# A change to a kernel

A Trainium2 kernel in raw Bass. Each change is traced through the code before it is run; then its result is given, and at the end why.

## The inputs

From the reference program:

~~~python
kernel_name = 'mk_flamingo_gated_d1_seqx_r8_e16fd3'
~~~

The reference program's inputs, by name, type and shape:

~~~text
x: float32 [32, 64, 128]
ctx_1024: float32 [32, 64, 128]
g_xattn: float32 [1]
g_ffn: float32 [1]
L0_xattn_w_q: float32 [128, 128]
L0_xattn_w_k: float32 [128, 128]
L0_xattn_w_v: float32 [128, 128]
L0_xattn_w_o: float32 [128, 128]
L0_ffn_Wr: float32 [128, 8]
L0_ffn_Wg: float32 [8, 128, 64]
L0_ffn_Wu: float32 [8, 128, 64]
L0_ffn_Wd: float32 [8, 64, 128]
L0_ffn_Sg: float32 [128, 128]
L0_ffn_Su: float32 [128, 128]
L0_ffn_Sd: float32 [128, 128]
L0_ffn_expert_bias: float32 [8]
~~~

## The kernel

This version passes the check below.

~~~python
from contextlib import ExitStack
import concourse.bass as bass
from concourse import mybir
F32 = mybir.dt.float32
F32R = mybir.dt.float32r
U32 = mybir.dt.uint32
ALU = mybir.AluOpType
ACT = mybir.ActivationFunctionType
AX = mybir.AxisListType
P = 128
SEQ = 64
SEQS = P // SEQ
HEADS, HD = 16, 8
PAIRS = HEADS // 2
QUADS = 4
SCALE = HD ** -0.5
EPS = 1e-5
EXPERTS, FE, FS = 8, 64, 128
F0 = 6 * FE
F1 = 2 * FE + FS
FALL = F0 + F1
CHUNKS = FALL // P
C_ID, C_MASK, C_IOTA, C_ONES, C_END = 0, 128, 132, 140, 204
A_Q, A_K, A_V, A_O, A_END = 0, 128, 256, 384, 512
E_G0, E_U0, E_R = 0, F0, 2 * F0
E_G1 = E_R + EXPERTS
E_U1 = E_G1 + F1
E_D = E_U1 + F1
E_END = E_D + CHUNKS * P
def block_kernel(nc, x, ctxT, gates, consts, w_attn, w_ffn, expert_bias, out):
    n_tiles = x.shape[0] // P
    x_tiles = x.rearrange("(t p) d -> p t d", p=P)
    out_tiles = out.rearrange("(t p) d -> t p d", p=P)
    last = n_tiles - 1
    with ExitStack() as stack:
        def sbuf(name, shape, dt=F32):
            return stack.enter_context(nc.sbuf_tensor(name, shape, dt))
        def sem(name):
            return stack.enter_context(nc.semaphore(name))
        cst = sbuf("cst", [P, C_END])
        wa = sbuf("wa", [P, A_END])
        we = sbuf("we", [P, E_END])
        we_hi = sbuf("we_hi", [P, E_D], F32R)
        we_lo = sbuf("we_lo", [P, E_D], F32R)
        bias = sbuf("bias", [P, EXPERTS])
        g_in = sbuf("g_in", [P, 2])
        g_tanh = sbuf("g_tanh", [P, 2])
        pows = sbuf("pows", [P, 3])
        ident = cst[:, C_ID:C_ID + P]
        head_mask = cst[:, C_MASK:C_MASK + 4]
        iota = cst[:, C_IOTA:C_IOTA + EXPERTS]
        x_all = sbuf("x_all", [P, n_tiles, P])
        ctx = sbuf("ctx", [P, 2, P])
        st1 = sbuf("st1", [P, 6])
        mv1 = sbuf("mv1", [P, 2])
        ve1 = sbuf("ve1", [P, 1])
        rstd1 = sbuf("rstd1", [P, 1])
        xln = sbuf("xln", [P, 2, P])
        xlnT = sbuf("xlnT", [P, P])
        qT = sbuf("qT", [P, 2, P])
        kT = sbuf("kT", [P, P])
        km = sbuf("km", [P, 2, SEQS, 4, SEQ])
        vx = sbuf("vx", [P, 2, SEQS * QUADS, 2, 48])
        row_max = sbuf("row_max", [P, HEADS])
        probs = sbuf("probs", [P, 2, HEADS, SEQ])
        pT = sbuf("pT", [P, PAIRS, P])
        rden = sbuf("rden", [P, P])
        oT = sbuf("oT", [P, P])
        x1 = sbuf("x1", [P, 2, P])
        st2 = sbuf("st2", [P, 6])
        mv2 = sbuf("mv2", [P, 2])
        ve2 = sbuf("ve2", [P, 1])
        rstd2 = sbuf("rstd2", [P, 1])
        x2ln = sbuf("x2ln", [P, P])
        x2h = sbuf("x2h", [P, P], F32R)
        x2l = sbuf("x2l", [P, P], F32R)
        logits = sbuf("logits", [P, EXPERTS])
        top = sbuf("top", [P, 8])
        top_at = sbuf("top_at", [P, 8], U32)
        top_atf = sbuf("top_atf", [P, 8])
        e21 = sbuf("e21", [P, 1])
        den2 = sbuf("den2", [P, 1])
        half_p = sbuf("half_p", [P, 2])
        pick = sbuf("pick", [P, 2, EXPERTS])
        rw = sbuf("rw", [P, EXPERTS + FS // FE])
        th = sbuf("th", [P, FALL])
        sg = sbuf("sg", [P, FALL])
        hu = sbuf("hu", [P, FALL])
        hw = sbuf("hw", [P, FALL])
        hT = sbuf("hT", [P, CHUNKS, P])
        outb = sbuf("outb", [P, 2, P])
        def bank(name):
            return stack.enter_context(nc.psum_tensor(name, [P, 512], F32))
        ps_s = stack.enter_context(nc.psum_tensor("ps_s", [P, HEADS, SEQ], F32))
        ps_t = [bank("ps_t0"), bank("ps_t1")]
        ps_g, ps_u, ps_qkv, ps_o = bank("ps_g"), bank("ps_u"), bank("ps_qkv"), bank("ps_o")
        Q, K, V, XT = (ps_qkv[:, P * i:P * (i + 1)] for i in range(4))
        Y2 = XT
        O, _, Y1, X2T = (ps_o[:, P * i:P * (i + 1)] for i in range(4))
        D = ps_t[0][:, 0:P]
        consts_in, attn_in, x_in, x_rest_in = sem("consts_in"), sem("attn_in"), sem("x_in"), sem("x_rest_in")
        ffn_in, small_in = sem("ffn_in"), sem("small_in")
        ctx_in = [sem("ctx_in0"), sem("ctx_in1")]
        stored = [sem("stored0"), sem("stored1")]
        we_hi_ready, we_lo_ready = sem("we_hi_ready"), sem("we_lo_ready")
        pows_ready, vx_zeroed, rw_half, gates_ready = sem("pows_ready"), sem("vx_zeroed"), sem("rw_half"), sem("gates_ready")
        st1_done, mv1_ready, rstd1_ready, ve1_done, xln_ready = sem("st1_done"), sem("mv1_ready"), sem("rstd1_ready"), sem("ve1_done"), sem("xln_ready")
        xT_ready, xlnT_ready, qkv_ready = sem("xT_ready"), sem("xlnT_ready"), sem("qkv_ready")
        kT_ready, qT_ready, vx_ready, km_ready = sem("kT_ready"), sem("qT_ready"), sem("vx_ready"), sem("km_ready")
        s_half_done, scores_ready, max_done = sem("s_half_done"), sem("scores_ready"), sem("max_done")
        shifted = [sem("shifted0"), sem("shifted1")]
        probs_ready = [sem("probs_ready0"), sem("probs_ready1")]
        pT_ready = [sem("pT_ready0"), sem("pT_ready1")]
        pT_copied = [sem("pT_copied0"), sem("pT_copied1")]
        den_ready, pv_ready, rden_done, oT_ready, y1_ready = sem("den_ready"), sem("pv_ready"), sem("rden_done"), sem("oT_ready"), sem("y1_ready")
        x1_done, st2_done, mv2_ready, ve2_done, rstd2_ready = sem("x1_done"), sem("st2_done"), sem("mv2_ready"), sem("ve2_done"), sem("rstd2_ready")
        x2ln_ready, x2T_ready, x2h_ready, x2l_ready = sem("x2ln_ready"), sem("x2T_ready"), sem("x2h_ready"), sem("x2l_ready")
        gu_ready = [sem("gu_ready0"), sem("gu_ready1")]
        th_ready = [sem("th_ready0"), sem("th_ready1")]
        sg_done = [sem("sg_done0"), sem("sg_done1")]
        hu_ready = [sem("hu_ready0"), sem("hu_ready1")]
        hw_ready = [sem("hw_ready0"), sem("hw_ready1")]
        logits_done, top_done, top_ready, e21_ready = sem("logits_done"), sem("top_done"), sem("top_ready"), sem("e21_ready")
        den2_done, p1_done, p2_done = sem("den2_done"), sem("p1_done"), sem("p2_done")
        picked, rw_done = sem("picked"), sem("rw_done")
        hT_ready = [sem("hT_ready0"), sem("hT_ready1")]
        hT_copied = [sem("hT_copied0"), sem("hT_copied1")]
        y2_ready, out_ready = sem("y2_ready"), sem("out_ready")
        block = stack.enter_context(nc.Block())
        def wait(eng, semaphore, value):
            if isinstance(value, int) and value <= 0:
                return
            eng.wait_ge(semaphore, value)
        def wait_apart(eng, semaphore, value, settled):
            if not isinstance(value, int):
                eng.wait_ge(settled, 1)
            wait(eng, semaphore, value)
        def run_steps(eng, step):
            for s in range(-2, 2):
                step(s, s % 2, s)
            with eng.Fori(2, last - 2, 2) as s:
                step(s, 0, 2)
                step(s + 1, 1, 3)
            for s in range(last - 1, last + 3):
                step(s, s % 2, s)
        def exists(t):
            return 0 <= t <= last
        part = [slice(0, F0), slice(F0, FALL)]
        g_cols = [slice(E_G0, E_G0 + F0), slice(E_G1, E_G1 + F1)]
        u_cols = [slice(E_U0, E_U0 + F0 + EXPERTS), slice(E_U1, E_U1 + F1)]
        width = [F0, F1]
        def v_window(slot, b, pair):
            c = pair % 2
            return vx[:, slot, QUADS * b + pair // 2, :, :].rearrange("p c w -> p (c w)")[:, 32 * c:32 * c + 32]
        @block.sync
        def _(sp):
            sp.dma_start(x_all[:, 0:2, :], x_tiles[:, 0:2, :]).then_inc(x_in, 16)
            sp.dma_start(cst[:], consts).then_inc(consts_in, 16)
            sp.dma_start(wa[:], w_attn).then_inc(attn_in, 16)
            sp.dma_start(x_all[:, 2:, :], x_tiles[:, 2:, :]).then_inc(x_rest_in, 16)
            def step(s, slot, k):
                n, q = s + 1, s - 2
                if exists(k + 1):
                    if k + 1 >= 2:
                        wait(sp, qkv_ready, n - 1)
                    sp.dma_start(ctx[:, 1 - slot, :], ctxT[:, bass.ds(n * P, P)]).then_inc(ctx_in[1 - slot], 16)
                if exists(k - 2):
                    wait(sp, out_ready, q + 1)
                    sp.dma_start(out_tiles[bass.ds(q, 1), :, :].rearrange("o p d -> p (o d)"),
                                 outb[:, slot, :]).then_inc(stored[slot], 16)
            run_steps(sp, step)
            sp.wait_ge(stored[0], 16 * ((n_tiles + 1) // 2))
            sp.wait_ge(stored[1], 16 * (n_tiles // 2))
        @block.scalar
        def _(act):
            act.dma_start(g_in[:], gates.partition_broadcast(P)).then_inc(small_in, 16)
            act.dma_start(bias[:], expert_bias.partition_broadcast(P)).then_inc(small_in, 16)
            act.dma_start(we[:], w_ffn).then_inc(ffn_in, 16)
            act.wait_ge(small_in, 32)
            act.activation(g_tanh[:], g_in[:], ACT.Tanh).then_inc(gates_ready, 1)
            act.wait_ge(vx_zeroed, 1)
            def step(s, slot, k):
                m, n, a, p, q = s + 2, s + 1, s, s - 1, s - 2
                hT_parts = ((0, range(3)), (1, range(3, CHUNKS)))
                def copy_hT(f, chunks):
                    wait(act, hT_ready[f], q + 1)
                    act.copy(hT[:, chunks[0]:chunks[-1] + 1, :],
                             ps_t[f][:, 0:len(chunks) * P].rearrange("p (c t) -> p c t", t=P)).then_inc(hT_copied[f], 1)
                def copy_pT(c):
                    wait(act, pT_ready[c], a + 1)
                    act.copy(pT[:, 4 * c:4 * c + 4, :], ps_t[c][:].rearrange("p (c t) -> p c t", t=P)).then_inc(pT_copied[c], 1)
                if exists(k + 1):
                    wait(act, qkv_ready, n + 1)
                    wait(act, km_ready, n)
                    act.copy(kT[:], K).then_inc(kT_ready, 1)
                    act.copy(qT[:, 1 - slot, :], Q).then_inc(qT_ready, 1)
                if exists(k - 2):
                    copy_hT(*hT_parts[0])
                if exists(k + 1):
                    for h2 in range(2):
                        rows = slice(SEQ * h2, SEQ * (h2 + 1))
                        v_copy = act.copy(vx[rows, 1 - slot, :, :, HD * h2:HD * (h2 + 1)],
                                          V[rows, :].rearrange("p (bg c d) -> p bg c d", c=2, d=HD))
                    v_copy.then_inc(vx_ready, 1)
                if exists(k - 2):
                    copy_hT(*hT_parts[1])
                if exists(k - 1):
                    wait(act, x2T_ready, p + 1)
                    act.copy(x2h[:], X2T).then_inc(x2h_ready, 1)
                if exists(k):
                    for c in range(2):
                        wait(act, shifted[c], a + 1)
                        half = probs[:, slot, 8 * c:8 * c + 8, :]
                        act.activation(half, half, ACT.Exp, scale=SCALE).then_inc(probs_ready[c], 1)
                if exists(k - 1):
                    wait(act, gu_ready[0], p + 1)
                    act.activation(th[:, part[0]], ps_g[:, 0:F0], ACT.Tanh, scale=0.5).then_inc(th_ready[0], 1)
                if exists(k):
                    copy_pT(0)
                    copy_pT(1)
                if exists(k - 1):
                    wait(act, top_ready, p + 1)
                    act.activation(e21[:], top[:, 0:1], ACT.Exp, bias=top[:, 1:2], scale=-1.0).then_inc(e21_ready, 1)
                    wait(act, gu_ready[1], p + 1)
                    act.activation(th[:, part[1]], ps_g[:, 0:F1], ACT.Tanh, scale=0.5).then_inc(th_ready[1], 1)
                if exists(k + 2):
                    wait(act, xT_ready, m + 1)
                    act.copy(xlnT[:], XT).then_inc(xlnT_ready, 1)
            run_steps(act, step)
        @block.gpsimd
        def _(pool):
            pool.memset(pows[:, 0:1], -0.5)
            pool.memset(pows[:, 2:3], EPS)
            pool.memset(pows[:, 1:2], -1.0).then_inc(pows_ready, 1)
            pool.memset(rw[:], 0.5).then_inc(rw_half, 1)
            pool.wait_ge(pows_ready, 1)
            pool.wait_ge(rw_half, 1)
            pool.wait_ge(consts_in, 16)
            def inverse_root(t, mv, ve, rstd, mv_ready, ve_done, rstd_ready):
                wait(pool, mv_ready, t + 1)
                pool.tensor_tensor(ve[:], mv[:, 1:2], pows[:, 2:3], ALU.add).then_inc(ve_done, 1)
                wait(pool, ve_done, t + 1)
                pool.tensor_tensor(rstd[:], ve[:], pows[:, 0:1], ALU.pow).then_inc(rstd_ready, 1)
            def step(s, slot, k):
                m, n, p = s + 2, s + 1, s - 1
                if exists(k - 1):
                    inverse_root(p, mv2, ve2, rstd2, mv2_ready, ve2_done, rstd2_ready)
                if exists(k + 2):
                    inverse_root(m, mv1, ve1, rstd1, mv1_ready, ve1_done, rstd1_ready)
                if exists(k + 1):
                    wait(pool, kT_ready, n + 1)
                    keys = kT[:].rearrange("p (b o k) -> p b o k", b=SEQS, o=1).broadcast_to([P, SEQS, 4, SEQ])
                    mask = head_mask.rearrange("p (o j u) -> p o j u", o=1, u=1).broadcast_to([P, SEQS, 4, SEQ])
                    pool.tensor_tensor(km[:, 1 - slot, :, :, :], keys, mask, ALU.mult).then_inc(km_ready, 1)
                if exists(k - 1):
                    wait_apart(pool, top_ready, p + 1, pows_ready)
                    pool.tensor_copy(top_atf[:], top_at[:])
                    wait_apart(pool, e21_ready, p + 1, pows_ready)
                    pool.tensor_scalar(den2[:], e21[:], 2.0, 2.0, ALU.mult, ALU.add).then_inc(den2_done, 1)
                    wait(pool, den2_done, p + 1)
                    pool.tensor_tensor(half_p[:, 0:1], den2[:], pows[:, 1:2], ALU.pow).then_inc(p1_done, 1)
                    wait(pool, p1_done, p + 1)
                    pool.tensor_tensor(half_p[:, 1:2], e21[:], half_p[:, 0:1], ALU.mult).then_inc(p2_done, 1)
                    wait_apart(pool, p2_done, p + 1, pows_ready)
                    for i in range(2):
                        pick_i = pool.tensor_scalar(pick[:, i, :], iota, top_atf[:, i:i + 1], half_p[:, i:i + 1],
                                                    ALU.is_equal, ALU.mult)
                    pick_i.then_inc(picked, 1)
                    wait(pool, picked, p + 1)
                    pool.tensor_tensor(rw[:, 0:EXPERTS], pick[:, 0, :], pick[:, 1, :], ALU.add).then_inc(rw_done, 1)
                    wait(pool, rw_done, p + 1)
                    for f in range(2):
                        wait(pool, hu_ready[f], p + 1)
                        e0, e1 = part[f].start // FE, part[f].stop // FE
                        pool.tensor_tensor(hw[:, part[f]].rearrange("p (e f) -> p e f", f=FE),
                                           hu[:, part[f]].rearrange("p (e f) -> p e f", f=FE),
                                           rw[:, e0:e1].rearrange("p (e o) -> p e o", o=1).broadcast_to([P, e1 - e0, FE]),
                                           ALU.mult).then_inc(hw_ready[f], 1)
            run_steps(pool, step)
        @block.vector
        def _(dve):
            dve.memset(vx[:], 0.0).then_inc(vx_zeroed, 1)
            dve.wait_ge(x_in, 16)
            dve.wait_ge(gates_ready, 1)
            def gated_part(f, p):
                dve.scalar_tensor_tensor(sg[:, part[f]], th[:, part[f]], 1.0, ps_g[:, 0:width[f]], ALU.add, ALU.mult) \
                   .then_inc(sg_done[f], 1)
            def up_part(f, p):
                wait(dve, sg_done[f], p + 1)
                dve.tensor_tensor(hu[:, part[f]], sg[:, part[f]], ps_u[:, 0:width[f]], ALU.mult).then_inc(hu_ready[f], 1)
            def step(s, slot, k):
                m, a, p, q = s + 2, s, s - 1, s - 2
                if exists(k + 2):
                    if k == 0:
                        dve.wait_ge(x_rest_in, 16)
                    x_m = x_all[:, bass.ds(m, 1), :].rearrange("p o d -> p (o d)")
                    dve.bn_stats(st1[:], x_m).then_inc(st1_done, 1)
                if exists(k - 1):
                    wait(dve, y1_ready, p + 1)
                    dve.scalar_tensor_tensor(x1[:, 1 - slot, :], Y1, g_tanh[:, 0:1],
                                             x_all[:, bass.ds(p, 1), :].rearrange("p o d -> p (o d)"),
                                             ALU.mult, ALU.add).then_inc(x1_done, 1)
                    wait(dve, x1_done, p + 1)
                    dve.bn_stats(st2[:], x1[:, 1 - slot, :]).then_inc(st2_done, 1)
                    wait_apart(dve, st2_done, p + 1, gates_ready)
                    dve.bn_aggr(mv2[:], st2[:]).then_inc(mv2_ready, 1)
                if exists(k + 2):
                    if not exists(k - 1):
                        dve.wait_ge(st1_done, k + 3)
                    dve.bn_aggr(mv1[:], st1[:]).then_inc(mv1_ready, 1)
                if exists(k):
                    wait(dve, scores_ready, a + 1)
                    dve.tensor_reduce(row_max[:], ps_s[:], AX.X, ALU.max).then_inc(max_done, 1)
                if exists(k - 1):
                    wait(dve, rstd2_ready, p + 1)
                    dve.tensor_scalar(x2ln[:], x1[:, 1 - slot, :], mv2[:, 0:1], rstd2[:, 0:1], ALU.subtract, ALU.mult) \
                       .then_inc(x2ln_ready, 1)
                def shift(c):
                    heads = slice(8 * c, 8 * c + 8)
                    dve.tensor_tensor(probs[:, slot, heads, :], ps_s[:, heads, :],
                                      row_max[:, heads].rearrange("p (h o) -> p h o", o=1).broadcast_to([P, 8, SEQ]),
                                      ALU.subtract).then_inc(shifted[c], 1)
                if exists(k):
                    wait(dve, max_done, a + 1)
                    shift(0)
                if exists(k - 1):
                    wait(dve, x2h_ready, p + 1)
                    dve.tensor_tensor(x2l[:], X2T, x2h[:].bitcast(F32), ALU.subtract).then_inc(x2l_ready, 1)
                if exists(k):
                    shift(1)
                if exists(k - 2):
                    wait(dve, y2_ready, q + 1)
                    if k - 2 >= 2:
                        wait(dve, stored[slot], (q - (k % 2)) * 8)
                    dve.scalar_tensor_tensor(outb[:, slot, :], Y2, g_tanh[:, 1:2], x1[:, slot, :],
                                             ALU.mult, ALU.add).then_inc(out_ready, 1)
                if exists(k + 2):
                    wait(dve, rstd1_ready, m + 1)
                    dve.tensor_scalar(xln[:, slot, :], x_m, mv1[:, 0:1], rstd1[:, 0:1], ALU.subtract, ALU.mult) \
                       .then_inc(xln_ready, 1)
                if exists(k - 1):
                    if k == 1:
                        dve.wait_ge(small_in, 32)
                    wait(dve, th_ready[0], p + 1)
                    dve.tensor_tensor(logits[:], ps_u[:, F0:F0 + EXPERTS], bias[:], ALU.add).then_inc(logits_done, 1)
                    gated_part(0, p)
                    wait_apart(dve, logits_done, p + 1, gates_ready)
                    dve.max(top[:], logits[:]).then_inc(top_done, 1)
                    up_part(0, p)
                    wait_apart(dve, top_done, p + 1, gates_ready)
                    dve.max_index(top_at[:], top[:], logits[:]).then_inc(top_ready, 1)
                if exists(k):
                    wait(dve, den_ready, a + 1)
                    dve.reciprocal(rden[:], D).then_inc(rden_done, 1)
                    wait(dve, pv_ready, a + 1)
                    wait(dve, rden_done, a + 1)
                    dve.tensor_tensor(oT[:], O, rden[:], ALU.mult).then_inc(oT_ready, 1)
                if exists(k - 1):
                    wait(dve, th_ready[1], p + 1)
                    gated_part(1, p)
                    up_part(1, p)
                if k == -1:
                    dve.wait_ge(ffn_in, 16)
                    dve.tensor_copy(we_hi[:], we[:, 0:E_D]).then_inc(we_hi_ready, 1)
                    dve.wait_ge(we_hi_ready, 1)
                    dve.tensor_tensor(we_lo[:], we[:, 0:E_D], we_hi[:].bitcast(F32), ALU.subtract).then_inc(we_lo_ready, 1)
            run_steps(dve, step)
        @block.tensor
        def _(pe):
            def scores(a, slot, half):
                for b in range(SEQS):
                    for quad in (half, half + 2):
                        rows = slice(32 * quad, 32 * quad + 32)
                        cols = slice(SEQ * b, SEQ * (b + 1))
                        mm = pe.matmul(ps_s[cols, 4 * quad:4 * quad + 4, :], qT[rows, slot, cols], km[rows, slot, b, :, :],
                                       start=True, stop=True, tile_position=(32 * quad, SEQ * b))
                return mm
            def gate_up(f):
                for ps, cols, ready in ((ps_g, g_cols[f], None), (ps_u, u_cols[f], gu_ready[f])):
                    out_cols = ps[:, 0:cols.stop - cols.start]
                    pe.matmul(out_cols, x2h[:], we_lo[:, cols], start=True, stop=False)
                    pe.matmul(out_cols, x2h[:], we_hi[:, cols], start=False, stop=False)
                    mm = pe.matmul(out_cols, x2l[:], we_hi[:, cols], start=False, stop=True)
                    if ready is not None:
                        mm.then_inc(ready, 1)
            def step(s, slot, k):
                m, n, a, p, q = s + 2, s + 1, s, s - 1, s - 2
                hT_parts = ((0, range(3)), (1, range(3, CHUNKS)))
                if exists(k - 1):
                    wait(pe, oT_ready, p + 1)
                    pe.matmul(Y1, oT[:], wa[:, A_O:A_O + P], start=True, stop=True).then_inc(y1_ready, 1)
                if exists(k):
                    wait(pe, s_half_done, a + 1)
                    scores(a, slot, 1).then_inc(scores_ready, 1)
                if exists(k + 1):
                    wait(pe, ctx_in[1 - slot], (n - ((k + 1) % 2)) * 8 + 16)
                    wait(pe, xlnT_ready, n + 1)
                    pe.matmul(K, wa[:, A_K:A_K + P], ctx[:, 1 - slot, :], start=True, stop=True)
                    pe.matmul(Q, wa[:, A_Q:A_Q + P], xlnT[:], start=True, stop=True)
                    for b in range(SEQS):
                        for h2 in range(2):
                            mm = pe.matmul(V[SEQ * h2:SEQ * (h2 + 1), SEQ * b:SEQ * (b + 1)],
                                           ctx[:, 1 - slot, SEQ * b:SEQ * (b + 1)],
                                           wa[:, A_V + SEQ * h2:A_V + SEQ * (h2 + 1)],
                                           start=True, stop=True, tile_position=(0, SEQ * h2))
                    mm.then_inc(qkv_ready, 1)
                if exists(k - 2):
                    for f, chunks in hT_parts:
                        wait(pe, hw_ready[f], q + 1)
                        if f == 0 and exists(k - 1):
                            wait(pe, rden_done, p + 1)
                        for i, c in enumerate(chunks):
                            mm = pe.transpose(ps_t[f][:, P * i:P * (i + 1)], hw[:, P * c:P * (c + 1)], ident)
                        mm.then_inc(hT_ready[f], 1)
                if exists(k - 1):
                    wait(pe, x2ln_ready, p + 1)
                    pe.transpose(X2T, x2ln[:], ident).then_inc(x2T_ready, 1)
                if exists(k - 2):
                    if exists(k + 1):
                        wait(pe, vx_ready, n + 1)
                    for f, chunks in hT_parts:
                        wait(pe, hT_copied[f], q + 1)
                        for c in chunks:
                            mm = pe.matmul(Y2, hT[:, c, :], we[:, E_D + P * c:E_D + P * (c + 1)],
                                           start=(c == 0), stop=(c == CHUNKS - 1))
                    mm.then_inc(y2_ready, 1)
                if exists(k - 1):
                    if k == 1:
                        pe.wait_ge(we_lo_ready, 1)
                    wait(pe, x2l_ready, p + 1)
                    wait(pe, hu_ready[1], p)
                    gate_up(0)
                if exists(k):
                    for c in range(2):
                        wait(pe, probs_ready[c], a + 1)
                        for i in range(4):
                            h = 8 * c + 2 * i
                            mm = pe.transpose(ps_t[c][:, P * i:P * (i + 1)],
                                              probs[:, slot, h:h + 2, :].rearrange("p h k -> p (h k)"), ident)
                        mm.then_inc(pT_ready[c], 1)
                if exists(k + 1):
                    wait(pe, shifted[1], n)
                    wait(pe, km_ready, n + 1)
                    wait(pe, qT_ready, n + 1)
                    scores(n, 1 - slot, 0).then_inc(s_half_done, 1)
                if exists(k):
                    wait(pe, pT_copied[0], a + 1)
                    wait(pe, pT_copied[1], a + 1)
                    for c in range(2):
                        for quad in range(QUADS):
                            mm = pe.matmul(D[32 * quad:32 * quad + 32, :], cst[:, C_ONES + 32 * c:C_ONES + 32 * (c + 1)],
                                           pT[:, 2 * quad + c, :], start=(c == 0), stop=(c == 1), tile_position=(0, 32 * quad))
                    mm.then_inc(den_ready, 1)
                    for b in range(SEQS):
                        cols = slice(SEQ * b, SEQ * (b + 1))
                        for c in range(2):
                            for quad in range(QUADS):
                                pair = 2 * quad + c
                                mm = pe.matmul(O[32 * quad:32 * quad + 32, cols], v_window(slot, b, pair), pT[:, pair, cols],
                                               start=(c == 0), stop=(c == 1), tile_position=(0, 32 * quad))
                    mm.then_inc(pv_ready, 1)
                if exists(k - 1):
                    wait(pe, hu_ready[0], p + 1)
                    gate_up(1)
                if exists(k + 2):
                    if k == -2:
                        pe.wait_ge(consts_in, 16)
                        pe.wait_ge(attn_in, 16)
                    wait(pe, xln_ready, m + 1)
                    if exists(k - 2):
                        wait(pe, out_ready, q + 1)
                    if exists(k + 1):
                        wait(pe, vx_ready, n + 1)
                    pe.transpose(XT, xln[:, slot, :], ident).then_inc(xT_ready, 1)
            run_steps(pe, step)
def kernel(x, ctx_1024, g_xattn, g_ffn, L0_xattn_w_q, L0_xattn_w_k, L0_xattn_w_v, L0_xattn_w_o, L0_ffn_Wr,
           L0_ffn_Wg, L0_ffn_Wu, L0_ffn_Wd, L0_ffn_Sg, L0_ffn_Su, L0_ffn_Sd, L0_ffn_expert_bias):
    import numpy as np
    import concourse.bacc as bacc
    from concourse.bass_utils import run_bass_kernel_spmd
    shape = x.shape
    rows = shape[0] * shape[1]
    consts = np.zeros((P, C_END), np.float32)
    r = np.arange(P)
    consts[r, C_ID + r] = 1
    consts[r, C_MASK + r % 32 // HD] = 1
    consts[:, C_IOTA:C_IOTA + EXPERTS] = np.arange(EXPERTS)
    for c in range(2):
        for d in range(HD):
            consts[r, C_ONES + 32 * c + 16 * c + HD * (r // SEQ) + d] = 1
    wv = np.asarray(L0_xattn_w_v).reshape(PAIRS, 2, HD, P).transpose(1, 0, 2, 3).reshape(P, P)
    w_attn = np.concatenate([np.asarray(L0_xattn_w_q).T, np.asarray(L0_xattn_w_k).T, wv.T, np.asarray(L0_xattn_w_o).T], axis=1)
    def features(w, shared):
        return np.concatenate([np.asarray(w).transpose(1, 0, 2).reshape(P, EXPERTS * FE), np.asarray(shared)], axis=1)
    wg, wu = features(L0_ffn_Wg, L0_ffn_Sg), features(L0_ffn_Wu, L0_ffn_Su)
    wd = np.concatenate([np.asarray(L0_ffn_Wd).reshape(EXPERTS * FE, P), np.asarray(L0_ffn_Sd)], axis=0)
    wd = wd.reshape(CHUNKS, P, P).transpose(1, 0, 2).reshape(P, CHUNKS * P)
    w_ffn = np.concatenate([wg[:, :F0], wu[:, :F0], np.asarray(L0_ffn_Wr), wg[:, F0:], wu[:, F0:], wd], axis=1)
    arrays = {
        "x": np.asarray(x).reshape(rows, P),
        "ctxT": np.asarray(ctx_1024).reshape(rows, P).T,
        "gates": np.concatenate([np.asarray(g_xattn), np.asarray(g_ffn)]),
        "consts": consts,
        "w_attn": w_attn,
        "w_ffn": w_ffn,
        "expert_bias": np.asarray(L0_ffn_expert_bias),
    }
    arrays = {k: np.ascontiguousarray(v) for k, v in arrays.items()}
    nc = bacc.Bacc("TRN2", target_bir_lowering=False, num_devices=1)
    args = [nc.dram_tensor(k, v.shape, mybir.dt.from_np(v.dtype), kind="ExternalInput").ap() for k, v in arrays.items()]
    out = nc.dram_tensor("out", (rows, P), F32, kind="ExternalOutput").ap()
    block_kernel(nc, *args, out)
    got = run_bass_kernel_spmd(nc, [arrays], core_ids=[0])
    return got.results[0]["out"].reshape(shape)
~~~

## The check

Each version is built for the chip and then run in the instruction-level simulator with its race detector on. The run must end, and the outputs must be finite and agree with the reference within bounds. A version can fail by a data race, a semaphore race, a deadlock, NaN or inf, wrong values, a read of memory that it has not written, or a refusal by the build. The simulator fills memory that was never written with NaN and refuses most reads of bytes that still belong to an earlier tile.

## Change 1, to the kernel above

~~~diff
--- before.py
+++ after.py
@@ -107,15 +107,17 @@
         st1_done, mv1_ready, rstd1_ready, ve1_done, xln_ready = sem("st1_done"), sem("mv1_ready"), sem("rstd1_ready"), sem("ve1_done"), sem("xln_ready")
         xT_ready, xlnT_ready, qkv_ready = sem("xT_ready"), sem("xlnT_ready"), sem("qkv_ready")
         kT_ready, qT_ready, vx_ready, km_ready = sem("kT_ready"), sem("qT_ready"), sem("vx_ready"), sem("km_ready")
-        s_half_done, scores_ready, max_done = sem("s_half_done"), sem("scores_ready"), sem("max_done")
+        s_half_done, scores_ready = sem("s_half_done"), sem("scores_ready")
+        max_done = [sem("max_done0"), sem("max_done1")]
         shifted = [sem("shifted0"), sem("shifted1")]
         probs_ready = [sem("probs_ready0"), sem("probs_ready1")]
         pT_ready = [sem("pT_ready0"), sem("pT_ready1")]
         pT_copied = [sem("pT_copied0"), sem("pT_copied1")]
-        den_ready, pv_ready, rden_done, oT_ready, y1_ready = sem("den_ready"), sem("pv_ready"), sem("rden_done"), sem("oT_ready"), sem("y1_ready")
+        den_ready, rden_done, pv_ready, oT_ready, y1_ready = sem("den_ready"), sem("rden_done"), sem("pv_ready"), sem("oT_ready"), sem("y1_ready")
         x1_done, st2_done, mv2_ready, ve2_done, rstd2_ready = sem("x1_done"), sem("st2_done"), sem("mv2_ready"), sem("ve2_done"), sem("rstd2_ready")
         x2ln_ready, x2T_ready, x2h_ready, x2l_ready = sem("x2ln_ready"), sem("x2T_ready"), sem("x2h_ready"), sem("x2l_ready")
-        gu_ready = [sem("gu_ready0"), sem("gu_ready1")]
+        g_ready = [sem("g_ready0"), sem("g_ready1")]
+        u_ready = [sem("u_ready0"), sem("u_ready1")]
         th_ready = [sem("th_ready0"), sem("th_ready1")]
         sg_done = [sem("sg_done0"), sem("sg_done1")]
         hu_ready = [sem("hu_ready0"), sem("hu_ready1")]
@@ -186,6 +188,10 @@
                     wait(act, hT_ready[f], q + 1)
                     act.copy(hT[:, chunks[0]:chunks[-1] + 1, :],
                              ps_t[f][:, 0:len(chunks) * P].rearrange("p (c t) -> p c t", t=P)).then_inc(hT_copied[f], 1)
+                def exponentials(c):
+                    wait(act, shifted[c], a + 1)
+                    half = probs[:, slot, 8 * c:8 * c + 8, :]
+                    act.activation(half, half, ACT.Exp, scale=SCALE).then_inc(probs_ready[c], 1)
                 def copy_pT(c):
                     wait(act, pT_ready[c], a + 1)
                     act.copy(pT[:, 4 * c:4 * c + 4, :], ps_t[c][:].rearrange("p (c t) -> p c t", t=P)).then_inc(pT_copied[c], 1)
@@ -194,38 +200,34 @@
                     wait(act, km_ready, n)
                     act.copy(kT[:], K).then_inc(kT_ready, 1)
                     act.copy(qT[:, 1 - slot, :], Q).then_inc(qT_ready, 1)
-                if exists(k - 2):
-                    copy_hT(*hT_parts[0])
-                if exists(k + 1):
                     for h2 in range(2):
                         rows = slice(SEQ * h2, SEQ * (h2 + 1))
                         v_copy = act.copy(vx[rows, 1 - slot, :, :, HD * h2:HD * (h2 + 1)],
                                           V[rows, :].rearrange("p (bg c d) -> p bg c d", c=2, d=HD))
                     v_copy.then_inc(vx_ready, 1)
                 if exists(k - 2):
+                    copy_hT(*hT_parts[0])
                     copy_hT(*hT_parts[1])
                 if exists(k - 1):
                     wait(act, x2T_ready, p + 1)
                     act.copy(x2h[:], X2T).then_inc(x2h_ready, 1)
                 if exists(k):
-                    for c in range(2):
-                        wait(act, shifted[c], a + 1)
-                        half = probs[:, slot, 8 * c:8 * c + 8, :]
-                        act.activation(half, half, ACT.Exp, scale=SCALE).then_inc(probs_ready[c], 1)
-                if exists(k - 1):
-                    wait(act, gu_ready[0], p + 1)
+                    exponentials(0)
+                    copy_pT(0)
+                    exponentials(1)
+                if exists(k - 1):
+                    wait(act, g_ready[0], p + 1)
                     act.activation(th[:, part[0]], ps_g[:, 0:F0], ACT.Tanh, scale=0.5).then_inc(th_ready[0], 1)
-                if exists(k):
-                    copy_pT(0)
-                    copy_pT(1)
-                if exists(k - 1):
                     wait(act, top_ready, p + 1)
                     act.activation(e21[:], top[:, 0:1], ACT.Exp, bias=top[:, 1:2], scale=-1.0).then_inc(e21_ready, 1)
-                    wait(act, gu_ready[1], p + 1)
-                    act.activation(th[:, part[1]], ps_g[:, 0:F1], ACT.Tanh, scale=0.5).then_inc(th_ready[1], 1)
+                if exists(k):
+                    copy_pT(1)
                 if exists(k + 2):
                     wait(act, xT_ready, m + 1)
                     act.copy(xlnT[:], XT).then_inc(xlnT_ready, 1)
+                if exists(k - 1):
+                    wait(act, g_ready[1], p + 1)
+                    act.activation(th[:, part[1]], ps_g[:, 0:F1], ACT.Tanh, scale=0.5).then_inc(th_ready[1], 1)
             run_steps(act, step)
         @block.gpsimd
         def _(pool):
@@ -242,16 +244,25 @@
                 wait(pool, ve_done, t + 1)
                 pool.tensor_tensor(rstd[:], ve[:], pows[:, 0:1], ALU.pow).then_inc(rstd_ready, 1)
             def step(s, slot, k):
-                m, n, p = s + 2, s + 1, s - 1
+                m, n, p, q = s + 2, s + 1, s - 1, s - 2
+                def weigh(f, t):
+                    wait(pool, hu_ready[f], t + 1)
+                    e0, e1 = part[f].start // FE, part[f].stop // FE
+                    pool.tensor_tensor(hw[:, part[f]].rearrange("p (e f) -> p e f", f=FE),
+                                       hu[:, part[f]].rearrange("p (e f) -> p e f", f=FE),
+                                       rw[:, e0:e1].rearrange("p (e o) -> p e o", o=1).broadcast_to([P, e1 - e0, FE]),
+                                       ALU.mult).then_inc(hw_ready[f], 1)
+                if exists(k - 2):
+                    weigh(1, q)
                 if exists(k - 1):
                     inverse_root(p, mv2, ve2, rstd2, mv2_ready, ve2_done, rstd2_ready)
-                if exists(k + 2):
-                    inverse_root(m, mv1, ve1, rstd1, mv1_ready, ve1_done, rstd1_ready)
                 if exists(k + 1):
                     wait(pool, kT_ready, n + 1)
                     keys = kT[:].rearrange("p (b o k) -> p b o k", b=SEQS, o=1).broadcast_to([P, SEQS, 4, SEQ])
                     mask = head_mask.rearrange("p (o j u) -> p o j u", o=1, u=1).broadcast_to([P, SEQS, 4, SEQ])
                     pool.tensor_tensor(km[:, 1 - slot, :, :, :], keys, mask, ALU.mult).then_inc(km_ready, 1)
+                if exists(k + 2):
+                    inverse_root(m, mv1, ve1, rstd1, mv1_ready, ve1_done, rstd1_ready)
                 if exists(k - 1):
                     wait_apart(pool, top_ready, p + 1, pows_ready)
                     pool.tensor_copy(top_atf[:], top_at[:])
@@ -269,13 +280,7 @@
                     wait(pool, picked, p + 1)
                     pool.tensor_tensor(rw[:, 0:EXPERTS], pick[:, 0, :], pick[:, 1, :], ALU.add).then_inc(rw_done, 1)
                     wait(pool, rw_done, p + 1)
-                    for f in range(2):
-                        wait(pool, hu_ready[f], p + 1)
-                        e0, e1 = part[f].start // FE, part[f].stop // FE
-                        pool.tensor_tensor(hw[:, part[f]].rearrange("p (e f) -> p e f", f=FE),
-                                           hu[:, part[f]].rearrange("p (e f) -> p e f", f=FE),
-                                           rw[:, e0:e1].rearrange("p (e o) -> p e o", o=1).broadcast_to([P, e1 - e0, FE]),
-                                           ALU.mult).then_inc(hw_ready[f], 1)
+                    weigh(0, p)
             run_steps(pool, step)
         @block.vector
         def _(dve):
@@ -283,6 +288,7 @@
             dve.wait_ge(x_in, 16)
             dve.wait_ge(gates_ready, 1)
             def gated_part(f, p):
+                wait(dve, th_ready[f], p + 1)
                 dve.scalar_tensor_tensor(sg[:, part[f]], th[:, part[f]], 1.0, ps_g[:, 0:width[f]], ALU.add, ALU.mult) \
                    .then_inc(sg_done[f], 1)
             def up_part(f, p):
@@ -290,18 +296,29 @@
                 dve.tensor_tensor(hu[:, part[f]], sg[:, part[f]], ps_u[:, 0:width[f]], ALU.mult).then_inc(hu_ready[f], 1)
             def step(s, slot, k):
                 m, a, p, q = s + 2, s, s - 1, s - 2
+                def halves(c):
+                    return slice(8 * c, 8 * c + 8)
+                def maximum(c):
+                    dve.tensor_reduce(row_max[:, halves(c)], ps_s[:, halves(c), :], AX.X, ALU.max).then_inc(max_done[c], 1)
+                def shift(c):
+                    wait(dve, max_done[c], a + 1)
+                    dve.tensor_tensor(probs[:, slot, halves(c), :], ps_s[:, halves(c), :],
+                                      row_max[:, halves(c)].rearrange("p (h o) -> p h o", o=1).broadcast_to([P, 8, SEQ]),
+                                      ALU.subtract).then_inc(shifted[c], 1)
+                if exists(k - 1):
+                    wait(dve, y1_ready, p + 1)
+                    dve.scalar_tensor_tensor(x1[:, 1 - slot, :], Y1, g_tanh[:, 0:1],
+                                             x_all[:, bass.ds(p, 1), :].rearrange("p o d -> p (o d)"),
+                                             ALU.mult, ALU.add).then_inc(x1_done, 1)
                 if exists(k + 2):
                     if k == 0:
                         dve.wait_ge(x_rest_in, 16)
                     x_m = x_all[:, bass.ds(m, 1), :].rearrange("p o d -> p (o d)")
                     dve.bn_stats(st1[:], x_m).then_inc(st1_done, 1)
                 if exists(k - 1):
-                    wait(dve, y1_ready, p + 1)
-                    dve.scalar_tensor_tensor(x1[:, 1 - slot, :], Y1, g_tanh[:, 0:1],
-                                             x_all[:, bass.ds(p, 1), :].rearrange("p o d -> p (o d)"),
-                                             ALU.mult, ALU.add).then_inc(x1_done, 1)
                     wait(dve, x1_done, p + 1)
                     dve.bn_stats(st2[:], x1[:, 1 - slot, :]).then_inc(st2_done, 1)
+                if exists(k - 1):
                     wait_apart(dve, st2_done, p + 1, gates_ready)
                     dve.bn_aggr(mv2[:], st2[:]).then_inc(mv2_ready, 1)
                 if exists(k + 2):
@@ -310,19 +327,15 @@
                     dve.bn_aggr(mv1[:], st1[:]).then_inc(mv1_ready, 1)
                 if exists(k):
                     wait(dve, scores_ready, a + 1)
-                    dve.tensor_reduce(row_max[:], ps_s[:], AX.X, ALU.max).then_inc(max_done, 1)
+                    maximum(0)
                 if exists(k - 1):
                     wait(dve, rstd2_ready, p + 1)
                     dve.tensor_scalar(x2ln[:], x1[:, 1 - slot, :], mv2[:, 0:1], rstd2[:, 0:1], ALU.subtract, ALU.mult) \
                        .then_inc(x2ln_ready, 1)
-                def shift(c):
-                    heads = slice(8 * c, 8 * c + 8)
-                    dve.tensor_tensor(probs[:, slot, heads, :], ps_s[:, heads, :],
-                                      row_max[:, heads].rearrange("p (h o) -> p h o", o=1).broadcast_to([P, 8, SEQ]),
-                                      ALU.subtract).then_inc(shifted[c], 1)
-                if exists(k):
-                    wait(dve, max_done, a + 1)
+                if exists(k):
                     shift(0)
+                if exists(k):
+                    maximum(1)
                 if exists(k - 1):
                     wait(dve, x2h_ready, p + 1)
                     dve.tensor_tensor(x2l[:], X2T, x2h[:].bitcast(F32), ALU.subtract).then_inc(x2l_ready, 1)
@@ -341,23 +354,24 @@
                 if exists(k - 1):
                     if k == 1:
                         dve.wait_ge(small_in, 32)
-                    wait(dve, th_ready[0], p + 1)
+                    wait(dve, u_ready[0], p + 1)
                     dve.tensor_tensor(logits[:], ps_u[:, F0:F0 + EXPERTS], bias[:], ALU.add).then_inc(logits_done, 1)
-                    gated_part(0, p)
                     wait_apart(dve, logits_done, p + 1, gates_ready)
                     dve.max(top[:], logits[:]).then_inc(top_done, 1)
-                    up_part(0, p)
                     wait_apart(dve, top_done, p + 1, gates_ready)
                     dve.max_index(top_at[:], top[:], logits[:]).then_inc(top_ready, 1)
+                    gated_part(0, p)
+                    up_part(0, p)
                 if exists(k):
                     wait(dve, den_ready, a + 1)
                     dve.reciprocal(rden[:], D).then_inc(rden_done, 1)
+                if exists(k - 1):
+                    gated_part(1, p)
+                if exists(k):
                     wait(dve, pv_ready, a + 1)
                     wait(dve, rden_done, a + 1)
                     dve.tensor_tensor(oT[:], O, rden[:], ALU.mult).then_inc(oT_ready, 1)
                 if exists(k - 1):
-                    wait(dve, th_ready[1], p + 1)
-                    gated_part(1, p)
                     up_part(1, p)
                 if k == -1:
                     dve.wait_ge(ffn_in, 16)
@@ -376,22 +390,32 @@
                                        start=True, stop=True, tile_position=(32 * quad, SEQ * b))
                 return mm
             def gate_up(f):
-                for ps, cols, ready in ((ps_g, g_cols[f], None), (ps_u, u_cols[f], gu_ready[f])):
+                for ps, cols, ready in ((ps_g, g_cols[f], g_ready[f]), (ps_u, u_cols[f], u_ready[f])):
                     out_cols = ps[:, 0:cols.stop - cols.start]
                     pe.matmul(out_cols, x2h[:], we_lo[:, cols], start=True, stop=False)
                     pe.matmul(out_cols, x2h[:], we_hi[:, cols], start=False, stop=False)
-                    mm = pe.matmul(out_cols, x2l[:], we_hi[:, cols], start=False, stop=True)
-                    if ready is not None:
-                        mm.then_inc(ready, 1)
+                    pe.matmul(out_cols, x2l[:], we_hi[:, cols], start=False, stop=True).then_inc(ready, 1)
             def step(s, slot, k):
                 m, n, a, p, q = s + 2, s + 1, s, s - 1, s - 2
                 hT_parts = ((0, range(3)), (1, range(3, CHUNKS)))
-                if exists(k - 1):
-                    wait(pe, oT_ready, p + 1)
-                    pe.matmul(Y1, oT[:], wa[:, A_O:A_O + P], start=True, stop=True).then_inc(y1_ready, 1)
-                if exists(k):
-                    wait(pe, s_half_done, a + 1)
-                    scores(a, slot, 1).then_inc(scores_ready, 1)
+                def transposed_products(f, chunks):
+                    wait(pe, hw_ready[f], q + 1)
+                    for i, c in enumerate(chunks):
+                        mm = pe.transpose(ps_t[f][:, P * i:P * (i + 1)], hw[:, P * c:P * (c + 1)], ident)
+                    mm.then_inc(hT_ready[f], 1)
+                def down(f, chunks):
+                    wait(pe, hT_copied[f], q + 1)
+                    for c in chunks:
+                        mm = pe.matmul(Y2, hT[:, c, :], we[:, E_D + P * c:E_D + P * (c + 1)],
+                                       start=(c == 0), stop=(c == CHUNKS - 1))
+                    return mm
+                def transposed_probs(c):
+                    wait(pe, probs_ready[c], a + 1)
+                    for i in range(4):
+                        h = 8 * c + 2 * i
+                        mm = pe.transpose(ps_t[c][:, P * i:P * (i + 1)],
+                                          probs[:, slot, h:h + 2, :].rearrange("p h k -> p (h k)"), ident)
+                    mm.then_inc(pT_ready[c], 1)
                 if exists(k + 1):
                     wait(pe, ctx_in[1 - slot], (n - ((k + 1) % 2)) * 8 + 16)
                     wait(pe, xlnT_ready, n + 1)
@@ -404,26 +428,25 @@
                                            wa[:, A_V + SEQ * h2:A_V + SEQ * (h2 + 1)],
                                            start=True, stop=True, tile_position=(0, SEQ * h2))
                     mm.then_inc(qkv_ready, 1)
+                if exists(k - 1):
+                    wait(pe, oT_ready, p + 1)
+                    pe.matmul(Y1, oT[:], wa[:, A_O:A_O + P], start=True, stop=True).then_inc(y1_ready, 1)
+                if exists(k):
+                    wait(pe, s_half_done, a + 1)
+                    scores(a, slot, 1).then_inc(scores_ready, 1)
                 if exists(k - 2):
-                    for f, chunks in hT_parts:
-                        wait(pe, hw_ready[f], q + 1)
-                        if f == 0 and exists(k - 1):
-                            wait(pe, rden_done, p + 1)
-                        for i, c in enumerate(chunks):
-                            mm = pe.transpose(ps_t[f][:, P * i:P * (i + 1)], hw[:, P * c:P * (c + 1)], ident)
-                        mm.then_inc(hT_ready[f], 1)
+                    transposed_products(*hT_parts[0])
+                    transposed_products(*hT_parts[1])
+                    if exists(k + 1):
+                        wait(pe, vx_ready, n + 1)
+                    down(*hT_parts[0])
                 if exists(k - 1):
                     wait(pe, x2ln_ready, p + 1)
                     pe.transpose(X2T, x2ln[:], ident).then_inc(x2T_ready, 1)
                 if exists(k - 2):
-                    if exists(k + 1):
-                        wait(pe, vx_ready, n + 1)
-                    for f, chunks in hT_parts:
-                        wait(pe, hT_copied[f], q + 1)
-                        for c in chunks:
-                            mm = pe.matmul(Y2, hT[:, c, :], we[:, E_D + P * c:E_D + P * (c + 1)],
-                                           start=(c == 0), stop=(c == CHUNKS - 1))
-                    mm.then_inc(y2_ready, 1)
+                    down(*hT_parts[1]).then_inc(y2_ready, 1)
+                if exists(k):
+                    transposed_probs(0)
                 if exists(k - 1):
                     if k == 1:
                         pe.wait_ge(we_lo_ready, 1)
@@ -431,13 +454,7 @@
                     wait(pe, hu_ready[1], p)
                     gate_up(0)
                 if exists(k):
-                    for c in range(2):
-                        wait(pe, probs_ready[c], a + 1)
-                        for i in range(4):
-                            h = 8 * c + 2 * i
-                            mm = pe.transpose(ps_t[c][:, P * i:P * (i + 1)],
-                                              probs[:, slot, h:h + 2, :].rearrange("p h k -> p (h k)"), ident)
-                        mm.then_inc(pT_ready[c], 1)
+                    transposed_probs(1)
                 if exists(k + 1):
                     wait(pe, shifted[1], n)
                     wait(pe, km_ready, n + 1)
@@ -451,17 +468,6 @@
                             mm = pe.matmul(D[32 * quad:32 * quad + 32, :], cst[:, C_ONES + 32 * c:C_ONES + 32 * (c + 1)],
                                            pT[:, 2 * quad + c, :], start=(c == 0), stop=(c == 1), tile_position=(0, 32 * quad))
                     mm.then_inc(den_ready, 1)
-                    for b in range(SEQS):
-                        cols = slice(SEQ * b, SEQ * (b + 1))
-                        for c in range(2):
-                            for quad in range(QUADS):
-                                pair = 2 * quad + c
-                                mm = pe.matmul(O[32 * quad:32 * quad + 32, cols], v_window(slot, b, pair), pT[:, pair, cols],
-                                               start=(c == 0), stop=(c == 1), tile_position=(0, 32 * quad))
-                    mm.then_inc(pv_ready, 1)
-                if exists(k - 1):
-                    wait(pe, hu_ready[0], p + 1)
-                    gate_up(1)
                 if exists(k + 2):
                     if k == -2:
                         pe.wait_ge(consts_in, 16)
@@ -472,6 +478,18 @@
                     if exists(k + 1):
                         wait(pe, vx_ready, n + 1)
                     pe.transpose(XT, xln[:, slot, :], ident).then_inc(xT_ready, 1)
+                if exists(k - 1):
+                    wait(pe, hu_ready[0], p + 1)
+                    gate_up(1)
+                if exists(k):
+                    for b in range(SEQS):
+                        cols = slice(SEQ * b, SEQ * (b + 1))
+                        for c in range(2):
+                            for quad in range(QUADS):
+                                pair = 2 * quad + c
+                                mm = pe.matmul(O[32 * quad:32 * quad + 32, cols], v_window(slot, b, pair), pT[:, pair, cols],
+                                               start=(c == 0), stop=(c == 1), tile_position=(0, 32 * quad))
+                    mm.then_inc(pv_ready, 1)
             run_steps(pe, step)
 def kernel(x, ctx_1024, g_xattn, g_ffn, L0_xattn_w_q, L0_xattn_w_k, L0_xattn_w_v, L0_xattn_w_o, L0_ffn_Wr,
            L0_ffn_Wg, L0_ffn_Wu, L0_ffn_Wd, L0_ffn_Sg, L0_ffn_Su, L0_ffn_Sd, L0_ffn_expert_bias):
~~~

### Trace

1. The hunks in order.
   - Semaphores: `max_done` becomes a pair. `gu_ready` splits into `g_ready[f]` and `u_ready[f]`.
   - ACT: the V copies join K and Q, the two hT copies sit together, the exponentials interleave with `copy_pT`, and `th` part 1 moves behind `xlnT`. Both Tanh calls now wait on `g_ready[f]`.
   - Pool: `weigh(1, q)` opens the step, `weigh(0, p)` ends it, and `km` precedes the first inverse root.
   - DVE: x1 comes before `st1`, and the maximum and shift run by halves. Logits wait on `u_ready[0]`, `gated_part` waits on `th_ready[f]`, and `gated_part(1)` precedes the `pv_ready` wait.
   - PE: `gate_up` increments twice, and QKV comes first. `rden_done` is dropped before the hw transposes, the down product is split, and prob transposes straddle `gate_up(0)`. XT and `gate_up(1)` precede the PV products.

2. Does dropping `wait(pe, rden_done, p + 1)` let hw transposes overwrite D in `ps_t[0]`? At k=2, q=0 and p=1. PE first runs `wait(pe, oT_ready, p + 1)`, value 2. On DVE, oT follows `wait(dve, rden_done, a + 1)` for that tile, so D was read. At k=last+2 no Y1 exists, but k=last+1 already waited for oT of the last tile. At k=1 the prob transposes also follow the Y1 wait for tile 0. This is covered.

3. Are the `ps_t` banks safe with the new interleaving? `transposed_probs(0)` follows `down(0)`, which waits `hT_copied[0]`. `transposed_probs(1)` follows `down(1)`, which waits `hT_copied[1]`. D follows both `pT_copied` waits, and the next hw transposes come after D on PE. Banks 0 and 1 are free at each write.

4. Does QKV at the start of the step collide in `ps_qkv`? It waits `xlnT_ready` n+1. The ACT copy of XT follows the K, Q and V copies of that step in the strict FIFO. XT itself waited `out_ready` q+1, so DVE finished Y2. The later Y2 writes wait `vx_ready` n+1 before `down(0)`. In `ps_o`, PV follows `gate_up(0)`, which waits `x2l_ready`; that covers both readers of X2T. No conflict appears in either bank.

5. Do the reordered queues deadlock? In a middle step, PE's QKV frees the ACT copies and Pool `km`. Y1 frees x1 and the statistics. X2T leads to x2h, and shift 0 to exp 0 and `transposed_probs(0)`. `x2l` frees `gate_up(0)`, and exp 1 follows `copy_pT(0)`. XT needs xln, which DVE issues before logits; `gate_up(1)` needs `hu_ready[0]`, issued before rden. ACT `th` part 1 needs XT and `g_ready[1]`, both ahead of PV. `gated_part(1)` precedes the wait for `pv_ready`, and PE reaches PV without needing it. Every edge points backwards, so no cycle appears.

6. Does the Pool move break reuse? `weigh(1, q)` reads rw before this step's rewrite of rw, and in between Pool waits `picked` p+1, incremented by a later Pool instruction than `weigh(1, q)`. hu part 1 is rewritten by `up_part(1, p)` only after DVE has waited `y2_ready` q+1, which needs `hT_copied[1]` and so `hw_ready[1]`. hw part 0 is rewritten after `top_ready`, which follows `u_ready[0]`, issued on PE after the transposes. That holds at k=last+1 too.

7. Does `bn_aggr(mv1)` still see st1 settled once x1 precedes it? `bn_stats(st1)` now stands before `bn_stats(st2)`, and `st2_done` p+1 is awaited before the aggregates. VectorE's queue is strict FIFO, as the Trainium skill's PSUM page states, so completed st2 covers st1. Each half of row_max has its own `max_done[c]` wait before its shift. These reads are held.

8. Who now orders the reads of `ps_u`? Before, `gu_ready[f]` fired on the last `ps_u` matmul, so `th_ready[f]` implied both banks. Now `gate_up` increments `g_ready[f]` after three `ps_g` matmuls, then issues three more into `ps_u`, ending with `u_ready[f]`. For f=0, DVE has `wait(dve, u_ready[0], p + 1)` before logits, and `up_part(0)` follows on the same engine. For f=1 no line waits on `u_ready[1]`. `up_part(1)` waits only `sg_done[1]`, whose chain is `gated_part(1)`, `th_ready[1]`, `g_ready[1]`. That chain ends before the `ps_u` matmuls complete.

9. Could another wait cover f=1? In a middle step, say k=2, DVE runs `wait(dve, pv_ready, a + 1)` and the oT multiply between `gated_part(1)` and `up_part(1)`. PE issues PV after `gate_up(1)`. The Trainium skill's TensorE page states that matmuls complete in program order, so `pv_ready` implies the `ps_u` group is finished. Trips k=1 to last hold on that.

10. What of the step k=last+1, where p=last? `exists(k-1)` is true, so PE runs `gate_up(1)` for the last tile and DVE runs `gated_part(1)` and `up_part(1)`. `exists(k)` is false, so the whole block with `den_ready`, `pv_ready` and oT is skipped. DVE goes from the sg multiply to `wait(dve, sg_done[1], last + 1)` and then reads `ps_u[:, 0:F1]`, 256 columns. PE's three matmuls into those 256 columns are ordered only by `u_ready[1]`, which nobody awaits. `run_steps` ends with range(last-1, last+3), so this trip is always reached.

11. Could timing or another edge close it? The last wait linked to PE on this path is `g_ready[1]`, signalled before the `ps_u` matmuls. `hu_ready[0]`, `top_ready` and `xT_ready` all precede them. Tanh and the sg multiply take time, which likely leaves correct values, but that is no ordering. One engine writes and another reads the same bank with nothing between.

12. Weighing: the buffer moves in steps 2 to 7 close, and steps 8 and 9 close for every trip with an attention tile. The missing edge at k=last+1 is present on every schedule, and it is an access pair that a race detector checks by ordering. Finite outputs may well agree. The forecast is a data race on `ps_u` between PE's `gate_up(1)` and DVE's `up_part(1)` for the last tile.

Verdict before the run: it fails with a data race (chance of passing: 5 in 100).

### Result

The version failed with a data race.

~~~text
PsumBankConflict: PSUM bank conflict (core 0): DVE READ(ps_u) and the earlier PE WRITE(ps_u) both use PSUM bank 5, partitions 0-31, and nothing orders them: the earlier instruction is PE instruction #1126 and engine DVE is only synchronized with PE instructions through #1123.
Prior Instruction I-1389 :  PE Matmult out=[dt.float32@ps_u_set:[[512, 128], [1, 256]]] in=[dt.float32r@we_hi_set+1032:[[1288, 128], [1, 256]], dt.float32r@x2l_set:[[128, 128], [1, 128]]] start_tensor_calc=False stop_tensor_calc=True tile_size=(128, 128) tile_position=(0, 0)  update:S[u_ready1]++1
Current Instruction I-816 : DVE TensorTensor wait:S[sg_done1]>=16 out=[dt.float32@hu_set+384:[[640, 128], [1, 256]]] in=[dt.float32@sg_set+384:[[640, 128], [1, 256]], dt.float32@ps_u_set:[[512, 128], [1, 256]]] op=AluOpType.mult  update:S[hu_ready1]++1
~~~

## Trying a fix

Step 10 found this: PE #1126, the last `ps_u` matmul, increments `u_ready1`, while DVE, which waits `sg_done1` >= 16 before its 256-column read, is synchronized only through #1123, three matmuls earlier. `up_part(1, p)` needs its own wait on `u_ready[1]`; part 0 already has one.

~~~diff
--- before.py
+++ after.py
@@ -373,4 +373,5 @@
                     dve.tensor_tensor(oT[:], O, rden[:], ALU.mult).then_inc(oT_ready, 1)
                 if exists(k - 1):
+                    wait(dve, u_ready[1], p + 1)
                     up_part(1, p)
                 if k == -1:
~~~

The wait orders DVE after all three part 1 matmuls into `ps_u`, on the last tile as on the others. `gate_up(1)` increments `u_ready[1]` once per tile and needs only `hu_ready[0]`, which DVE issues earlier, so no cycle arises. The next increment follows the next `hu_ready[0]`, hence this wait. The remaining risk is a fault in the drain step k=last+2 that the stop hid; its transposes, copies and `Y2` accesses appear ordered. Chance of passing: 93 in 100.

The patched version passed the check.

The run confirms the missing edge and finds no second fault in the simulator; the patched version was not run on a chip. The patch cures the fault, and while `exists(k)` holds, `pv_ready` already gave that order. Nothing of the change is lost. A `u_ready[1]` wait before ACT's part 1 Tanh would also serve, but would give up its overlap with the `ps_u` matmuls. The forecast's "needs only `hu_ready[0]`" holds for the wait directly before `gate_up(1)`; PE's queue has earlier waits ahead of it.

## Why change 1 failed

The rule that decides the case, from the Trainium skill's PSUM page, is that two engines on one bank and quadrant need an ordering. Before the change `gu_ready[f]` sat on the last `ps_u` matmul, so `th_ready` covered both banks.

On a chip the page gives `PSUM_COLLISION` and wrong reads if the accesses overlap. Tanh and the sg multiply may outlast the three matmuls, so whether they do overlap is not known.

The trace in hindsight. Steps 8 to 10 decided it, and they hold. Step 1 misreads one move on Pool: the inverse root for `mv2` still comes before `km`, and `km` now precedes only the one for `mv1`. That slip does not touch the verdict. Step 11's remark that values are likely correct stays open, since the detector stopped the failing version first.

To carry over. When one semaphore that covered two PSUM banks is split in two, list every reader of each bank and find the wait, direct or through another engine, that orders it after the writes to that bank; then check the drain steps, where a skipped block may take away a wait that covered the reader by accident.
